# A change to a kernel

A Trainium2 kernel in raw Bass. Each change is traced through the code before it is run; then its result is given, and at the end why.

## The inputs

From the reference program:

~~~python
kernel_name = 'mk_gps_d2_gnn_r8_85b6b7'
~~~

The reference program's inputs, by name, type and shape:

~~~text
x: float32 [1250, 768]
src: int32 [20000]
dst: int32 [20000]
L0_gnn_W: float32 [768, 768]
L0_gnn_b: float32 [768]
L0_mix_proj: float32 [256, 64]
L0_mix_ln1_g: float32 [768]
L0_mix_ln1_b: float32 [768]
L0_mix_ln2_g: float32 [768]
L0_mix_ln2_b: float32 [768]
L0_mix_W1: float32 [768, 384]
L0_mix_b1: float32 [384]
L0_mix_W2: float32 [384, 768]
L0_mix_b2: float32 [768]
L0_ffn_router_w: float32 [8, 768]
L0_ffn_w_fc: float32 [8, 768, 384]
L0_ffn_b_fc: float32 [8, 384]
L0_ffn_w_proj: float32 [8, 384, 768]
L0_ffn_b_proj: float32 [8, 768]
L1_gnn_W1: float32 [768, 256]
L1_gnn_a_src1: float32 [4, 64]
L1_gnn_a_dst1: float32 [4, 64]
L1_gnn_b1: float32 [256]
L1_gnn_W2: float32 [256, 256]
L1_gnn_a_src2: float32 [1, 256]
L1_gnn_a_dst2: float32 [1, 256]
L1_gnn_b2: float32 [256]
L1_gnn_Wm1: float32 [256, 256]
L1_gnn_bm1: float32 [256]
L1_gnn_Wm2: float32 [256, 768]
L1_gnn_bm2: float32 [768]
L1_mix_w_qkv: float32 [768, 2304]
L1_mix_w_proj: float32 [768, 768]
L1_mix_ln_in_g: float32 [768]
L1_mix_ln_in_b: float32 [768]
L1_mix_ln_out_g: float32 [768]
L1_mix_ln_out_b: float32 [768]
L1_ffn_Wg: float32 [768, 4]
L1_ffn_bg: float32 [4]
L1_ffn_W1: float32 [4, 768, 384]
L1_ffn_b1: float32 [4, 384]
L1_ffn_W2: float32 [4, 384, 768]
L1_ffn_b2: float32 [4, 768]
~~~

## The kernel

This version passes the check below. Parts that the changes do not touch are left out, as marked.

~~~python
from contextlib import ExitStack
import concourse.bass as bass
from concourse import mybir
F32 = mybir.dt.float32
BF16 = mybir.dt.bfloat16
F16 = mybir.dt.float16
I32 = mybir.dt.int32
U32 = mybir.dt.uint32
U16 = mybir.dt.uint16
ALU = mybir.AluOpType
ACT = mybir.ActivationFunctionType
AX = mybir.AxisListType
N, D = 1250, 768
PT = 125
NT = N // PT
KD = D // 128
HALF = D // 2
# ... lines 18 to 26 left out
HEADS0, DH0, M0 = 12, 64, 256
F0, EXP0 = 384, 8
KF = F0 // 128
# ... lines 30 to 38 left out
    def __init__(self, eng, sem, base=0):
        self.eng, self.sem, self.base, self.n = eng, sem, base, 0
# ... lines 41 to 44 left out
class Kit:
    def sem(self, name):
        self.sems.append(self.nc.alloc_semaphore(name=name))
        return self.sems[-1]
# ... lines 49 to 161 left out
class EdgePlaces:
    def __init__(self, nc, k, a, ctx):
        sb = lambda n, sh, d=F32: ctx.enter_context(nc.sbuf_tensor(n, sh, d))
        self.k, self.a = k, a
        self.loaded, self.steps, self.filled, self.cleared = (
            k.sem(f"edges_{n}") for n in ("loaded", "steps", "filled", "cleared"))
# ... lines 168 to 175 left out
    def clear(self, sp):
        sp.wait_ge(self.loaded, 2 * BOTH)
# ... lines 178 to 180 left out
    def keys(self, dve):
# ... lines 182 to 184 left out
        dve.wait_ge(self.loaded, 2 * BOTH)
# ... lines 186 to 202 left out
def ffn_and_counts(nc, k, a):
    split, iotas, zeroed, looped, hot, counted, kept, added, totalled, degreed, rooted = (
        k.sem(f"count_{s}") for s in ("split", "iota", "zeroed", "looped", "hot", "counted", "kept", "added", "totalled",
                                      "degreed", "rooted"))
    stats, aggregated, deviation, inverse, normal, turned, stored = (
        k.sem(f"ln2_{s}") for s in ("stats", "aggr", "std", "rstd", "normal", "turned", "stored"))
    weights, made, hidden, out, taken, biases, steps, rested = (
        k.sem(f"ffn0_{s}") for s in ("weights", "made", "hidden", "out", "taken", "biases", "steps", "rested"))
    k.features_back = k.lasting_sem("features_back")
    RING, UPS = 2 * EPER, 3 * KF
    with ExitStack() as ctx:
        sb = lambda n, sh, d=F32: ctx.enter_context(nc.sbuf_tensor(n, sh, d))
        A, B, G = sb("ffn0_w1", [128, KD, F0]), sb("ffn0_w2", [128, KF, D]), sb("ffn0_h", [128, KF, N])
# ... lines 216 to 223 left out
        root, half = sb("gcn_root", [PT, NT]), NT // 2
        bank = lambda p, n: k.PS[0:PT, 4 + p % 4, 0:n]
        with nc.Block() as block:
# ... lines 227 to 245 left out
            def _(pe):
# ... lines 247 to 260 left out
                def turn(t):
# ... lines 262 to 267 left out
                    mm.then_inc(turned, 1)
# ... lines 269 to 309 left out
            def _(act):
                def keep(g):
                    if g >= 2:
                        act.wait_ge(added, g - 1)
# ... lines 314 to 317 left out
                def fold(t):
                    act.wait_ge(turned, t + 1)
# ... lines 320 to 333 left out
                def deviate(i):
                    tiles = slice(half * i, half * (i + 1))
                    act.wait_ge(aggregated, half * (i + 1))
# ... lines 337 to 345 left out
                for t in range(NT):
                    act.activation(k.CT[:, t, t * PT:(t + 1) * PT], k.ident[0:PT, 0:PT], ACT.Copy).then_inc(looped, 1)
# ... lines 348 to 364 left out
            def _(dve):
# ... lines 366 to 372 left out
                def add(g):
                    tile = dve.value_load(k.ETILE[0:1, g:g + 1], min_val=0, max_val=NT - 1)
                    dve.wait_ge(kept, 3 * (g + 1))
                    if g:
                        dve.wait_ge(added, g)
                    rows = k.CT[:, bass.ds(tile, 1), :].rearrange("p o n -> p (o n)")
                    dve.tensor_tensor(rows, part[:, g % 2, :], rows, ALU.add).then_inc(added, 1)
                def normalise(t):
                    if t >= 3:
                        dve.wait_ge(turned, t - 2)
                    dve.tensor_scalar(H[:, t % 3, :], k.XN[:, t, :], mv[:, t, 0:1], rstd[:, t:t + 1],
                                      ALU.subtract, ALU.mult).then_inc(normal, 1)
                def rest(t):
                    link = Chain(dve, steps, 1 + t)
                    link(dve.tensor_tensor(k.X[:, t, :], k.X[:, t, :], bb[:], ALU.add))
                    dve.tensor_tensor(k.X[:, t, :], k.X[:, t, :], k.XN[:, t, :], ALU.add).then_inc(rested, 1)
                def take(t):
                    dve.wait_ge(out, t + 1)
                    dve.wait_ge(rested, t + 1)
                    dve.tensor_tensor(halves(k.X[:, t, :]), pair_bank(k, t), halves(k.X[:, t, :]), ALU.add).then_inc(taken, 1)
# ... lines 393 to 402 left out
                def measure(i):
# ... lines 404 to 406 left out
                    dve.wait_ge(stats, 2 * half * (i + 1))
                    for t in range(half * i, half * (i + 1)):
                        dve.bn_aggr(mv[:, t, :], st[:, t, :, :]).then_inc(aggregated, 1)
                def invert(i):
                    tiles = slice(half * i, half * (i + 1))
                    dve.wait_ge(aggregated, half * (i + 1))
# ... lines 413 to 460 left out
                dve.wait_ge(added, EGROUPS)
# ... lines 462 to 471 left out
                dve.reciprocal(k.dinv[:], root[:]).then_inc(rooted, 1)
DOWN_COUNTS = tuple(range(25 + 3 * t, min(28 + 3 * t, EGROUPS)) for t in range(6)) + ((),) * 4
assert DOWN_COUNTS[5][-1] == EGROUPS - 1
STARTS = ((0, 2), (2, 4), (4, NT))
SQUARES = {5: (0, 1), 6: (2, 3), 7: (4, 5), 8: (6, 7), 9: (8, 9)}
def opening(nc, k, a):
    stats, aggregated, root0, root1, small, normal, turned, stored = (
# ... lines 479 to 487 stand in the diff
        W, HS, F = sb("W", [128, KD, D]), sb("HS", [PT, 4, D]), sb("F", [128, 2, KD, PT])
        st, mv, std0, std1, r0, r01 = sb("st", [PT, NT, 2, 6]), sb("mv", [PT, NT, 2]), *(
            sb(n, [PT, NT]) for n in ("std0", "std1", "r0", "r01"))
        gc, gb, squares, pdup = sb("gc", [128, 2, KD]), sb("gb", [PT, 2, D]), sb("squares", [PT, 2, D]), sb("pdup", [128, 2, 2, DH0])
        edges = EdgePlaces(nc, k, a, ctx)
        col = lambda ap: ap.rearrange("p (t o) -> p t o", o=1)
        by_head = lambda ap: ap.rearrange("p (h d) -> p h d", d=DH0)
        pair = lambda t: k.PS[0:PT, 2 + 2 * (t % 2):4 + 2 * (t % 2), 0:HALF]
        with nc.Block() as block:
            @block.sync
            def _(sp):
# ... lines 499 to 502 left out
                for i, v in enumerate(("L0_mix_ln1_g", "L0_mix_ln1_b")):
                    send(sp, gb[:, i, :], spread(a[v], D), affine)
                for j in range(2):
                    sp.dma_start(pdup[:, :, j, :], a["L0_mix_proj"].rearrange("(c p) d -> p c d", p=128)).then_inc(loaded, 16)
                edges.clear(sp)
                for i in range(NT // 2):
                    sp.wait_ge(taken, 2 * i + 2)
# ... lines 510 to 516 stand in the diff
            @block.tensor
            def _(pe):
                def features(t):
                    if t == 0:
                        pe.wait_ge(weights, 16)
                    pe.wait_ge(stored, t + 1)
                    if t >= 2:
                        pe.wait_ge(taken, t - 1)
# ... lines 525 to 529 left out
                for t in range(NT):
# ... lines 531 to 533 left out
                    for c in range(KD):
                        mm = pe.transpose(k.PS[:, c // 3, (c % 3) * PT:(c % 3 + 1) * PT],
                                          k.XN[:, t, c * 128:(c + 1) * 128], k.ident[0:PT, 0:PT])
                    mm.then_inc(turned, 1)
# ... lines 538 to 541 left out
                    if t == 5:
                        pe.wait_ge(loaded, 32)
                        for c in range(2):
                            mm = pe.transpose(k.PS[:, 7, c * 128:(c + 1) * 128],
                                              pdup[:, c, :, :].rearrange("p a d -> p (a d)"), k.ident[:])
                        mm.then_inc(proj_turned, 1)
                features(NT - 1)
            @block.scalar
            def _(act):
# ... lines 551 to 562 left out
                with nc.allow_non_contiguous_dma(reason="one gain or shift per partition"):
                    for i, v in enumerate(("L0_mix_ln1_g", "L0_mix_ln1_b")):
                        act.dma_start(gc[:, i, :], a[v].rearrange("(k p) -> p k", p=128)).then_inc(folds, 16)
                roots(0)
                act.wait_ge(folds, 32)
                for t in range(NT):
                    act.wait_ge(turned, t + 1)
# ... lines 570 to 582 left out
                    for i in SQUARES.get(t, ()):
                        act.wait_ge(rows, i + 1)
                        if i >= 2:
                            act.wait_ge(summed, i - 1)
                        act.activation(by_head(squares[:, i % 2, :]), k.HV[:, i, :, 0:DH0], ACT.Square).then_inc(squared, 1)
                take(NT - 1)
            @block.vector
            def _(dve):
                def heads(t):
                    dve.tensor_tensor(k.HV[:, t, :, 0:DH0], by_head(k.XN[:, t, :]), by_head(gb[:, 0, :]), ALU.mult)\
                        .then_inc(gained, 1)
                    dve.wait_ge(gained, t + 1)
                    dve.tensor_tensor(k.HV[:, t, :, 0:DH0], k.HV[:, t, :, 0:DH0], by_head(gb[:, 1, :]), ALU.add)\
                        .then_inc(rows, 1)
                def plain_rows(t):
                    dve.wait_ge(turned, t + 1)
                    dve.wait_ge(gained, t + 1)
                    dve.tensor_scalar(k.XN[:, t, :], k.X[:, t, :], mv[:, t, 0:1], r0[:, t:t + 1],
                                      ALU.subtract, ALU.mult).then_inc(plain, 1)
                def sums(t):
                    dve.wait_ge(squared, t + 1)
                    dve.tensor_reduce(k.DG[:, t, :], by_head(squares[:, t % 2, :]), AX.X, ALU.add).then_inc(summed, 1)
                link = Chain(dve, small)
                def normalise(g):
                    lo, hi = STARTS[g]
                    for t in range(lo, hi):
                        if t % 2 == 0:
                            dve.wait_ge(k.x_loaded[t // 2], BOTH)
                        for h in range(2):
                            dve.bn_stats(st[:, t, h, :], k.X[:, t, h * HALF:(h + 1) * HALF]).then_inc(stats, 1)
# ... lines 613 to 624 left out
                    for t in range(lo, hi):
                        dve.tensor_scalar(k.XN[:, t, :], k.X[:, t, :], mv[:, t, 0:1], r01[:, t:t + 1],
                                          ALU.subtract, ALU.mult).then_inc(normal, 1)
                normalise(0)
                edges.keys(dve)
                normalise(1)
                normalise(2)
                edges.bins.count(dve)
                dve.wait_ge(normal, NT)
                dve.wait_ge(affine, 2 * BOTH)
                for t in range(3):
# ... lines 636 to 652 stand in the diff
                for t in range(7, NT):
                    plain_rows(t)
                dve.wait_ge(summed, NT)
                dve.tensor_scalar(k.DG[:], k.DG[:], 0.5 * SC0 * SC0, None, ALU.mult).then_inc(summed, 1)
def gcn(nc, k, a, load_more, route):
    opened, saved, evens, odds, summed, added = (
        k.sem(f"gcn_{s}") for s in ("opened", "saved", "evens", "odds", "summed", "added"))
    HS, dinv = k.XN, k.dinv
    with ExitStack() as ctx:
        block_of = ctx.enter_context(nc.sbuf_tensor("gcn_block", [PT, 2, NT, PT], F32))
        with nc.Block() as block:
# ... lines 664 to 670 left out
            def _(pe):
                route.gate_tensor(pe)
                for d in range(NT):
                    pe.wait_ge(opened, d + 1)
                    if d >= 2:
                        pe.wait_ge(added, d - 1)
# ... lines 677 to 686 left out
                    mm.then_inc(summed, 1)
# ... lines 688 to 694 left out
            def _(act):
                def open_block(d):
                    if d >= 2:
                        act.wait_ge(summed, d - 1)
# ... lines 699 to 717 left out
            def _(dve):
# ... lines 719 to 722 left out
                for t in range(NT):
                    dve.wait_ge(summed, t + 1)
                    dve.scalar_tensor_tensor(out=halves(k.X[:, t, :]), in0=pair_bank(k, t), scalar=dinv[:, t:t + 1],
                                             in1=halves(k.X[:, t, :]), op0=ALU.mult, op1=ALU.add).then_inc(added, 1)
                    dve.wait_ge(added, t + 1)
                    route.statistics(dve, t)
                    if t >= 2:
                        route.choose(dve, t - 2)
                    route.normalise(dve, t)
                route.choose(dve, NT - 2)
                route.choose(dve, NT - 1)
# ... lines 734 to 753 stand in the diff
        TOP = k.PS[0:PT, 7, 254:256]
        place = lambda h: h % 4
        score_bank = lambda p, g, i: (2 * (g % 2) if p == 0 else 0) + i
        with nc.Block() as block:
            if background is not None:
                @block.gpsimd
                def _(pool):
# ... lines 761 to 766 left out
            def _(pe):
                def score(p, g):
                    if p > 0:
                        pe.wait_ge(s["q"], 2 * G5 * p + 2 * g)
                    elif g >= 2:
                        pe.wait_ge(s["q"], 2 * (g - 1))
                    for t in (2 * g, 2 * g + 1):
# ... lines 774 to 780 stand in the diff
                    for i in range(2):
                        mm = pe.transpose(PEAKS[:, i, :], pk[:, i:i + 1], k.ident[0:PT, 0:PT])
                    mm.then_inc(s["peakT"], 1)
                def spread_tops(p):
                    pe.wait_ge(s["top"], p + 1)
                    pe.matmul(TOP, k.ones[0:1, 0:PT], g1[:], start=True, stop=True).then_inc(s["spread"], 1)
                def turn_q(h, g):
                    n = G5 * h + g
                    if n >= 2:
                        pe.wait_ge(s["qt"], n - 1)
                    for m in range(2):
                        for i in range(2):
                            mm = pe.transpose(k.PS[:, 2 + n % 2, (2 * m + i) * PT:(2 * m + i + 1) * PT],
                                              QE[:, place(h), 2 * g + i, m * 128:(m + 1) * 128], k.ident[0:PT, 0:PT])
# ... lines 795 to 808 stand in the diff
                    pe.wait_ge(s["qt"], G5 * (h + 1))
                    if h >= 1:
                        pe.wait_ge(s["tmp"], h)
                    for b, (lo, n) in enumerate(CHUNKS):
                        for m in range(2):
                            mm = pe.matmul(OUT(b, n), CX[:, m, :], QT[:, h % 2, m, lo:lo + n], start=(m == 0), stop=(m == 1))
                    mm.then_inc(s["ot"], 1)
                def turn_output(h):
                    pe.wait_ge(s["otT"], h + 1)
                    for t in range(NT):
                        mm = pe.transpose(NUM[:, t // 5, t % 5, :], OT[:, t * PT:(t + 1) * PT],
                                          k.ident[0:DH0 + 1, 0:DH0 + 1])
                    mm.then_inc(s["num"], 1)
                for g in range(G5):
                    score(0, g)
                turn_peaks(0)
                for p in range(PAIRS):
                    more = p < PAIRS - 1
                    pe.wait_ge(s["q"], 2 * G5 * (p + 1))
                    for i in range(2):
                        h = 2 * p + i
                        for g in range(G5):
# ... lines 831 to 845 left out
                turn_context(HEADS0 - 1)
                attend(HEADS0 - 1)
                turn_output(HEADS0 - 1)
            @block.scalar
            def _(act):
                def exps(p, g):
                    for i in range(2):
                        act.wait_ge(s["bias"], 2 * G5 * p + 2 * g + i + 1)
# ... lines 854 to 858 left out
                def keep_turned(h, g):
                    n = G5 * h + g
                    act.wait_ge(s["turned"], n + 1)
                    act.activation(QT[:, h % 2, :, 2 * g * PT:(2 * g + 2) * PT],
                                   k.PS[:, 2 + n % 2, 0:4 * PT].rearrange("p (m n) -> p m n", m=2),
                                   ACT.Identity, bias=eps[:]).then_inc(s["qt"], 1)
                def decay(h):
                    act.wait_ge(s["shift"], h // 2 + 1)
                    if h >= 1:
                        act.wait_ge(s["kp"], G5 * h)
                    act.activation(SK[:], RM[:, place(h), :], ACT.Exp, scale=SC, bias=NK[:, h % 2:h % 2 + 1])\
                        .then_inc(s["decay"], 1)
                def store_context(h):
                    act.wait_ge(s["ctx"], h + 1)
                    act.activation(CT1[:], CTX, ACT.Copy).then_inc(s["ct"], 1)
                def keep_context(h):
                    act.wait_ge(s["ctT"], h + 1)
                    act.activation(CX[:], CTXT, ACT.Copy).then_inc(s["cx"], 1)
                def keep_output(h):
                    act.wait_ge(s["ot"], h + 1)
                    for b, (lo, n) in enumerate(CHUNKS):
                        ins = act.activation(OT[:, lo:lo + n], OUT(b, n), ACT.Copy)
                    ins.then_inc(s["otT"], 1)
# ... lines 882 to 884 left out
                act.wait_ge(s["eps"], 1)
                for g in range(G5):
                    exps(0, g)
                for p in range(PAIRS):
                    for i in range(2):
                        h = 2 * p + i
                        for g in range(G5):
# ... lines 892 to 894 left out
                            if p < PAIRS - 1 and (i, g) in AHEAD:
# ... lines 896 to 901 left out
                keep_context(HEADS0 - 1)
                keep_output(HEADS0 - 1)
            @block.vector
            def _(dve):
                def biases(p, g):
                    dve.wait_ge(s["u"], G5 * p + g + 1)
                    for i in range(2):
                        h = 2 * p + i
                        rm = RM[:, place(h), 2 * g:2 * g + 2]
                        dve.tensor_reduce(rm, U(score_bank(p, g, i)), AX.X, ALU.max).then_inc(s["max"], 1)
                        dve.wait_ge(s["max"], 2 * G5 * p + 2 * g + i + 1)
# ... lines 913 to 916 left out
                        if g == G5 - 1:
                            dve.reduce_max(pk[:, i:i + 1], RM[:, place(h), :], AX.X).then_inc(s["peak"], 1)
                def top(p):
                    dve.wait_ge(s["peakT"], p + 1)
                    dve.tensor_reduce(g1[:].rearrange("p (a o) -> p a o", o=1), PEAKS, AX.X, ALU.max).then_inc(s["top"], 1)
                def shift(p):
                    dve.wait_ge(s["spread"], p + 1)
                    dve.tensor_scalar(NK[:], TOP, -SC, None, ALU.mult).then_inc(s["shift"], 1)
                def keys(h, part):
                    if part == 0:
                        dve.wait_ge(s["decay"], h + 1)
                        if h >= 1:
                            dve.wait_ge(s["ctx"], h)
# ... lines 930 to 935 stand in the diff
                        .then_inc(s["rden"], 1)
                    dve.wait_ge(s["rden"], h + 1)
                    dve.tensor_tensor(TM[:].rearrange("p (b c) d -> p b c d", b=2), NUM[:, :, :, 0:DH0],
                                      RD[:].rearrange("p (b c o) -> p b c o", b=2, o=1).to_broadcast([PT, 2, 5, DH0]),
                                      ALU.mult).then_inc(s["tmp"], 1)
                    dve.wait_ge(s["tmp"], h + 1)
# ... lines 942 to 947 stand in the diff
                for p in range(PAIRS):
                    dve.wait_ge(s["q"], 2 * G5 * (p + 1))
                    for i in range(2):
                        h = 2 * p + i
                        for g in range(G5):
                            if i == 0 and g == 0:
                                shift(p)
                            if p < PAIRS - 1 and (i, g) in AHEAD:
# ... lines 956 to 965 stand in the diff
        sb = lambda n, sh: ctx.enter_context(nc.sbuf_tensor(f"{name}_{n}", sh, F32))
        self.k, self.weights, self.func, self.src, self.chunks = k, (w1, b1, w2, b2), func, src, chunks
        self.loaded, self.made, self.stored, self.out, self.added, self.rested = (
            k.sem(f"{name}_{s}") for s in ("loaded", "hidden", "stored", "out", "added", "rested"))
        self.outs = hidden // 128
        self.A, self.B = sb("w1", [128, chunks, hidden]), sb("w2", [128, self.outs, D])
        self.ba, self.bb, self.G = sb("b1", [128, self.outs]), sb("b2", [PT, D]), sb("h", [128, self.outs, N])
    def load(self, sp):
        w1, b1, w2, b2 = self.weights
        sp.dma_start(self.A[:], chunks_of(w1)).then_inc(self.loaded, 16)
        sp.dma_start(self.ba[:], b1.rearrange("(k p) -> p k", p=128)).then_inc(self.loaded, 16)
        sp.dma_start(self.B[:], chunks_of(w2)).then_inc(self.loaded, 16)
        send(sp, self.bb, spread(b2, D), self.loaded)
    def arrived(self, sp):
        sp.wait_ge(self.loaded, 48 + BOTH)
    def up(self, pe):
        pe.wait_ge(self.loaded, 48 + BOTH)
# ... lines 983 to 990 left out
    def scalar(self, act):
        act.wait_ge(self.loaded, 48 + BOTH)
# ... lines 993 to 997 left out
    def down(self, pe, t):
        if t == 0:
            pe.wait_ge(self.stored, self.outs * len(CHUNKS))
        if t >= 2:
            pe.wait_ge(self.added, t - 1)
# ... lines 1003 to 1007 left out
    def vector(self, dve, t):
        k = self.k
        if t == 0:
            dve.wait_ge(self.loaded, 48 + BOTH)
            for i in range(NT):
                dve.tensor_tensor(k.X[:, i, :], k.X[:, i, :], self.bb[:], ALU.add).then_inc(self.rested, 1)
        dve.wait_ge(self.out, t + 1)
        dve.wait_ge(self.rested, t + 1)
        dve.tensor_tensor(halves(k.X[:, t, :]), pair_bank(k, t), halves(k.X[:, t, :]), ALU.add).then_inc(self.added, 1)
        dve.wait_ge(self.added, t + 1)
class RowRouter:
    TURN, SCORE = 4, 6
    def __init__(self, nc, k, name, gate, gate_bias, experts, top, transposed, ctx):
        sb = lambda n, sh, d=F32: ctx.enter_context(nc.sbuf_tensor(f"{name}_{n}", sh, d))
        self.k, self.gate, self.gate_bias, self.experts, self.top = k, gate, gate_bias, experts, top
# ... lines 1023 to 1027 left out
        (self.loaded, self.gates, self.counted, self.aggregated, self.deviation, self.inverse, self.normal,
         self.turned, self.stored, self.scored, self.copied, self.back, self.padded, self.logits, self.best, self.chosen) = (
            k.sem(f"{name}_{n}") for n in ("loaded", "gates", "counted", "aggr", "std", "rstd", "normal", "turned",
                                           "stored", "scored", "copied", "back", "padded", "logits", "best", "chosen"))
        self.kept = [k.sem(f"{name}_kept{i}") for i in range(2)]
        self.loads = 16 * (1 + (gate_bias is not None))
    def load(self, sp):
        if self.transposed:
            sp.dma_start(self.gr[:], self.gate).then_inc(self.loaded, 16)
        else:
            sp.dma_start(self.G[:], chunks_of(self.gate)).then_inc(self.loaded, 16)
        if self.gate_bias is not None:
            sp.dma_start(self.bg[:], spread(self.gate_bias, self.experts)).then_inc(self.loaded, 16)
# ... lines 1041 to 1051 left out
    def gate_tensor(self, pe):
        k, experts = self.k, self.experts
        pe.wait_ge(self.loaded, self.loads)
# ... lines 1055 to 1059 left out
    def gate_vector(self, dve):
# ... lines 1061 to 1066 left out
        dve.wait_ge(self.loaded, self.loads)
    def statistics(self, dve, t):
        k = self.k
        for h in range(2):
            dve.bn_stats(k.ST[:, t, h, :], k.X[:, t, h * HALF:(h + 1) * HALF]).then_inc(self.counted, 1)
# ... lines 1072 to 1077 left out
    def normalise(self, dve, t):
# ... lines 1079 to 1081 left out
        if t >= 2:
            dve.wait_ge(self.turned, t - 1)
# ... lines 1084 to 1086 left out
    def turn(self, pe, t):
# ... lines 1088 to 1094 left out
        mm.then_inc(self.turned, 1)
    def store(self, act, t):
        k = self.k
        act.wait_ge(self.turned, t + 1)
# ... lines 1099 to 1103 left out
    def score(self, pe, t):
# ... lines 1105 to 1108 left out
        if t:
            pe.wait_ge(self.copied, t)
# ... lines 1111 to 1114 left out
    def copy(self, act, t):
# ... lines 1116 to 1119 left out
        act.activation(self.L8[0:experts, :], k.PS[0:experts, self.SCORE, 0:PT], ACT.Copy).then_inc(self.copied, 1)
    def turn_back(self, pe, t):
        k, experts = self.k, self.experts
        pe.wait_ge(self.copied, t + 1)
# ... lines 1124 to 1148 left out
class Bins:
    def __init__(self, nc, k, name, ids, columns, bins, group, groups, POS, BG, bank, ctx):
        sb = lambda n, sh, d=F32: ctx.enter_context(nc.sbuf_tensor(f"{name}_{n}", sh, d))
        self.k, self.ids, self.columns, self.bins, self.group, self.groups = k, ids, columns, bins, group, groups
        self.POS, self.BG, self.bank = POS, BG, bank
        self.steps, self.counted, self.summed, self.read, self.positioned = (
            k.sem(f"{name}_{s}") for s in ("steps", "counted", "summed", "read", "positioned"))
        self.most = -(-columns * PT // group)
        self.hot, self.scan, self.zero = (sb(n, [PT, bins, columns]) for n in ("hot", "scan", "zero"))
        self.base, self.own, self.ng, self.cum, self.off = (sb(n, [PT, bins]) for n in ("base", "own", "ng", "cum", "off"))
# ... lines 1159 to 1165 left out
        k, ids, columns, bins, hot, scan, zero, base, own = (
            self.k, self.ids, self.columns, self.bins, self.hot, self.scan, self.zero, self.base, self.own)
# ... lines 1168 to 1180 left out
    def put(self, dve):
        k, columns, bins, group, most, link = self.k, self.columns, self.bins, self.group, self.most, self.link
        hot, scan, zero, base, ng, cum, off = self.hot, self.scan, self.zero, self.base, self.ng, self.cum, self.off
        more, place, POS = self.more, self.place, self.POS
        before, tot = self.sums[:, 0, :], self.sums[:, 1, :]
        over_cols = lambda ap: ap.rearrange("p (b o) -> p b o", o=1).to_broadcast([PT, bins, columns])
        dve.wait_ge(self.summed, 1)
# ... lines 1188 to 1213 left out
    def tensor(self, pe):
# ... lines 1215 to 1217 left out
        pe.matmul(k.PS[0:PT, self.bank, 64:64 + bins], k.ones[0:PT, 0:PT], self.own[:], start=True, stop=True)\
            .then_inc(self.summed, 1)
        pe.wait_ge(self.read, 1)
class SlotList:
    READY = 3
    def __init__(self, k, name, place, columns, groups, top, LT, TG, bank, hot, room):
        self.k, self.place, self.columns, self.groups, self.top = k, place, columns, groups, top
        self.LT, self.TG, self.bank, self.hot = LT, TG, bank, hot
        self.steps, self.lanes, self.valued, self.listed, self.taken, self.ready = (
            k.sem(f"{name}_{s}") for s in ("steps", "lanes", "valued", "listed", "taken", "ready"))
# ... lines 1228 to 1234 left out
    def vector(self, dve):
        k, columns, groups, top = self.k, self.columns, self.groups, self.top
# ... lines 1237 to 1282 left out
def experts_mlp(nc, k, name, b1, w2, b2, experts, top, W1, w1_loaded, W2, w2_loaded, out):
# ... lines 1284 to 1295 left out
    with ExitStack() as ctx:
        sb = lambda n, sh: ctx.enter_context(nc.sbuf_tensor(f"{name}_{n}", sh, F32))
# ... lines 1298 to 1303 left out
        XT, GT = cut(first, 2 * D, KD, PT), cut(first, 2 * D + KD * PT, KF, PT)
        Y, BR, HB = cut(second, 0, 2, D), cut(second, 2 * D, 2, D), second[:, 4 * D:4 * D + F0]
# ... lines 1306 to 1310 left out
        with nc.Block() as block:
# ... lines 1312 to 1427 left out
            def _(act):
                act.preload_act_table(ACT.Gelu)
                def rows(g, j):
# ... lines 1431 to 1459 left out
            def _(dve):
# ... lines 1461 to 1480 left out
                def rows(g, j):
# ... lines 1482 to 1486 left out
                    summed = dve.tensor_tensor(halves(Y[:, j % 2, :]), k.PS[0:PT, 5:7, 0:HALF], halves(BR[:, j % 2, :]),
# ... lines 1488 to 1502 left out
def front(nc, k, a, hx, AS8, RUN, W, kvS, W2, GT):
# ... lines 1504 to 1509 left out
    loaded, loaded2, affine, vectors, vectors2, key_weights, value_weights, back, far_made = (
        k.sem(f"front_{n}") for n in ("loaded", "loaded2", "affine", "vectors", "vectors2", "key_weights", "value_weights", "back", "far"))
    stats, aggregated, root4, root5, small, normal, turned, stored, dotted = (
        k.sem(f"front_{n}") for n in ("stats", "aggr", "root4", "root5", "small", "normal", "turned", "stored", "dotted"))
    features, kept, one, absents, run = (k.sem(f"front_{n}") for n in ("features", "kept", "one", "absent", "run"))
    keys, squared, copied, rooted, inverse, values, multiplied, summed = (
# ... lines 1516 to 1518 left out
    with ExitStack() as ctx:
        sb = lambda n, sh, d=F32: ctx.enter_context(nc.sbuf_tensor(f"front_{n}", sh, d))
# ... lines 1521 to 1530 left out
        with nc.Block() as block:
# ... lines 1532 to 1554 left out
            def _(pe):
# ... lines 1556 to 1563 left out
                def rows(t, weights, bank, ready):
# ... lines 1565 to 1763 left out
        sb = lambda n, sh: ctx.enter_context(nc.sbuf_tensor(f"{name}_{n}", sh, F32))
# ... lines 1765 to 1834 left out
def attention(nc, k, a, hx, AS8, RUN, W, kvS, W2, GT):
# ... lines 1836 to 1838 left out
    kv_turned, kv_kept, queries, squared, bare, stats, aggregated, small, rooted, normal, turned, stored = (
        k.sem(f"query_{n}") for n in ("kv_turned", "kv_kept", "made", "squared", "bare", "stats", "aggr", "small", "rooted",
                                      "normal", "turned", "stored"))
    affine, proj_weights, projected, added = (k.sem(f"proj_{n}") for n in ("affine", "weights", "made", "added"))
    biases, taken, cols, inverted, rows, opened, normed, related = (
        k.sem(f"gat1_{n}") for n in ("biases", "taken", "cols", "inverted", "rows", "opened", "normed", "related"))
    wide_bias, made2, kept2, absents2, run2, ends, out2, tidy, row_turned, row_kept, far_made, ones = (
        k.sem(f"gat2_{n}") for n in ("bias", "made", "kept", "absent", "run", "ends", "out", "tidy", "row_turned", "row_kept",
                                     "far", "ones"))
    with ExitStack() as ctx:
        sb = lambda n, sh, d=F32: ctx.enter_context(nc.sbuf_tensor(f"attention_{n}", sh, d))
# ... lines 1850 to 1856 left out
        sums, tmp = RUN[0:width + 1, 2, :], RUN[0:width, 3, :]
# ... lines 1858 to 1864 left out
        with nc.Block() as block:
# ... lines 1866 to 1894 left out
            def _(pe):
# ... lines 1896 to 1999 left out
                pe.wait_ge(ones, 1)
                for q in range(parts):
                    for t in range(NT):
# ... lines 2003 to 2009 left out
                        mm.then_inc(g2.summed, 1)
# ... lines 2011 to 2019 left out
                for t in range(NT):
                    if t == 0:
                        pe.wait_ge(tidy, 2 * parts)
                        pe.wait_ge(added, NT)
# ... lines 2024 to 2030 left out
            def _(act):
                def square(q):
                    act.wait_ge(queries, q + 1)
                    if q >= 2:
                        act.wait_ge(turned, q - 1)
                    act.activation(halves(A[:, q % 2, :]), pair, ACT.Square, accum_out=ss[:, q:q + 1]).then_inc(squared, 1)
# ... lines 2037 to 2040 left out
                def store(q):
                    act.wait_ge(turned, q + 1)
# ... lines 2043 to 2047 left out
                def take(h):
                    act.wait_ge(g1.summed, NT * (h + 1))
# ... lines 2050 to 2054 left out
                def finish(h):
                    act.wait_ge(normed, h + 1)
                    at = width * (h % 2)
                    act.activation(GT[at:at + width, h // 2, :], tmp, ACT.Relu, bias=bc[:, h:h + 1]).then_inc(related, 1)
# ... lines 2059 to 2064 left out
                act.wait_ge(affine, 32)
# ... lines 2066 to 2104 left out
            def _(dve):
                def bare_rows(q):
                    dve.wait_ge(squared, q + 1)
# ... lines 2108 to 2126 left out
                def share(h):
                    dve.wait_ge(opened, 16 * (h + 1))
                    dve.tensor_tensor(tmp, sums[0:width, :], tmp, ALU.mult).then_inc(normed, 1)
                def add(t):
                    dve.wait_ge(projected, t + 1)
                    dve.tensor_tensor(halves(k.X[:, t, :]), last, halves(k.X[:, t, :]), ALU.add).then_inc(added, 1)
# ... lines 2133 to 2142 left out
                def finish(q):
                    link = Chain(dve, ends, 2 * q)
                    dve.wait_ge(g2.summed, NT * (q + 1))
# ... lines 2146 to 2166 left out
                dve.wait_ge(turned, 1)
# ... lines 2168 to 2185 left out
                dve.wait_ge(g1.summed, heads * NT)
                dve.memset(hx2[:, :, HID:HID + 1], 1.0).then_inc(ones, 1)
# ... lines 2188 to 2213 left out
def experts_layer(nc, k, name, experts, top, b1, w2, b2, W1, w1_loaded, out):
    with nc.sbuf_tensor(f"{name}_W2", [128, experts, KF, D], F32) as W2:
        experts_mlp(nc, k, name, b1, w2, b2, experts, top, W1, w1_loaded, W2, k.sem(f"{name}_w2_loaded"), out)
    k.recycle()
def program(nc, a, out):
    with ExitStack() as ctx:
        sb = lambda n, s, d=F32: ctx.enter_context(nc.sbuf_tensor(n, s, d))
        k = Kit()
        k.nc, k.sems = nc, []
        k.PS = ctx.enter_context(nc.psum_tensor("PS", [128, 8, 512], F32))
        k.X = sb("X", [PT, NT, D])
# ... lines 2225 to 2228 left out
        k.ident, k.ones = sb("ident", [128, 128]), sb("ones", [128, 128])
        k.iota = sb("iota", [PT, 64])
        k.iota8, k.before = k.iota[:, 0:8], sb("before", [PT, PT])
        k.scrap = sb("scrap", [1, 8])
        k.ln_eps, k.ST = sb("ln_eps", [128, 1]), sb("ST", [PT, NT, 2, 6])
        epsd = k.sem("eps_made")
# ... lines 2235 to 2238 left out
        k.x_loaded = [k.sem(f"x_loaded{i}") for i in range(NT // 2)]
        setup(nc, k, a)
        def first_weights(c, name, experts, side):
            return (c.enter_context(nc.sbuf_tensor(f"{name}_W1", [128, experts, KD, F0], F32, side=side)),
                    k.lasting_sem(f"{name}_w1_loaded"))
        k.dinv = sb("dinv", [PT, NT])
        rows, counts, last = ExitStack(), ExitStack(), ExitStack()
        with ExitStack() as ce:
            k.KEY, k.EPOS = (ce.enter_context(nc.sbuf_tensor(n, [PT, EC], U32)) for n in ("KEY", "EPOS"))
            k.ETILE = ce.enter_context(nc.sbuf_tensor("ETILE", [PT, EGROUPS], I32))
            k.WORDS = ce.enter_context(nc.sbuf_tensor("edge_words", [PT, EGROUPS, EPER], U32))
            k.XN = rows.enter_context(nc.sbuf_tensor("XN_layer0", [PT, NT, D], F32, side="right"))
# ... lines 2251 to 2258 stand in the diff
                    favor(nc, k, a, background=lambda pool: scatter_edges(pool, k, 1))
                k.CT = counts.enter_context(nc.sbuf_tensor("CT", [PT, NT, N], U16, side="right"))
                ffn_and_counts(nc, k, a)
        k.recycle()
        with ExitStack() as cw:
            W1, w1_loaded = first_weights(cw, "moe0", EXP0, "left")
            with rows, counts, ExitStack() as c2:
                route = RowRouter(nc, k, "moe0_rt", a["L0_ffn_router_w"], None, EXP0, 2, True, c2)
# ... lines 2267 to 2271 left out
        with nc.sbuf_tensor("GT", [128, 2, N], F32) as GT:
            with ExitStack() as c1:
                tile = lambda n, sh, d=F32: c1.enter_context(nc.sbuf_tensor(n, sh, d))
                k.FT, k.CT = tile("FT_layer1", [128, KD, N]), tile("CTb", [PT, NT, N], U16)
                hx, AS8 = tile("hx", [PT, NT, HEADS1, HID // HEADS1 + 1]), tile("AS8", [PT, NT, 2 * HEADS1])
                RUN, W = tile("RUN", [128, HEADS1, N]), tile("mixer_W", [128, KD, D])
# ... lines 2278 to 2291 left out
def kernel(**inputs):
# ... lines 2293 to 2301 left out
    out = nc.dram_tensor("out", (N, D), F32, kind="ExternalOutput").ap()
    Kit.rows_dram = nc.dram_tensor("normal_rows", (N, D), F32, kind="Internal").ap()
    Kit.x_rows = nc.dram_tensor("x_rows", (N, D), F32, kind="Internal").ap()
    Kit.y_rows = nc.dram_tensor("y_rows", (2 * N, D), F32, kind="Internal").ap()
    Kit.edge_list = nc.dram_tensor("edge_list", (EGROUPS * EGROUP, 1), U32, kind="Internal").ap()
    Kit.features = nc.dram_tensor("gcn_features", (N, D), F32, kind="Internal").ap()
    Kit.arm_rows = {n: nc.dram_tensor(f"{n}_rows", (2 * h, N), F32, kind="Internal").ap() for n, h in (("arms1", HEADS1), ("arms2", 1))}
    Kit.inverse_rows = nc.dram_tensor("inverse_rows", (HEADS1, N), F32, kind="Internal").ap()
    Kit.counts = nc.dram_tensor("counts", (PT, NT, N), U16, kind="Internal").ap()
# ... lines 2311 to 2313 left out
~~~

## The check

Each version is built for the chip and then run in the instruction-level simulator with its race detector on. The run must end, and the outputs must be finite and agree with the reference within bounds. A version can fail by a data race, a semaphore race, a deadlock, NaN or inf, wrong values, a read of memory that it has not written, or a refusal by the build. The simulator fills memory that was never written with NaN and refuses most reads of bytes that still belong to an earlier tile. The race detector takes semaphore waits and drains, with what follows from them, as order. Queue order serves between TensorE's matmuls and transposes, except in the row-tile case below; on another engine it does not order a compute instruction's write after an earlier compute instruction's read, whatever the distance. It also counts as data races, when nothing orders them, two engines on one PSUM bank and 32-partition quadrant, reads included; two matmuls from different row tiles of one tiling mode into one bank and quadrant; and two Pool instructions in which different Q7 cores both read or both write the same 16 partitions, the cores being counted from each operand's start partition. A wait on an engine's compute instruction covers its earlier compute instructions. Most reads of SBUF or PSUM bytes last written under another tensor's name are refused, padding included.

## Change 1, to the kernel above

~~~diff
--- before.py
+++ after.py
@@ -479,9 +479,9 @@
         k.sem(f"ln0_{s}") for s in ("stats", "aggr", "root0", "root1", "small", "normal", "turned", "stored"))
     weights, made, taken = (k.sem(f"features_{s}") for s in ("weights", "made", "taken"))
     kept = k.features_kept = [k.lasting_sem(f"features_kept{i}") for i in range(2)]
-    folds, affine, gained, rows, plain, squared, summed, ones = (
-        k.sem(f"heads_{s}") for s in ("folds", "affine", "gained", "rows", "plain", "squared", "summed", "ones"))
-    loaded, proj_turned, copied = (k.sem(f"proj_{s}") for s in ("loaded", "turned", "copied"))
+    folds, affine, gained, rows, plain, squared, summed = (
+        k.sem(f"heads_{s}") for s in ("folds", "affine", "gained", "rows", "plain", "squared", "summed"))
+    loaded, proj_turned = (k.sem(f"proj_{s}") for s in ("loaded", "turned"))
     k.edges_placed = k.lasting_sem("edges_placed")
     with ExitStack() as ctx:
         sb = lambda n, sh: ctx.enter_context(nc.sbuf_tensor(f"open_{n}", sh, F32))
@@ -510,7 +510,6 @@
                     send(sp, rows_of(k.features)[:, 2 * i:2 * i + 2, :], HS[:, 2 * (i % 2):2 * (i % 2) + 2, :], kept[i % 2])
             @block.gpsimd
             def _(pool):
-                pool.memset(k.HV[:, :, :, DH0:DH0 + 1], 1.0).then_inc(ones, 1)
                 pool.wait_ge(edges.cleared, BOTH)
                 pool.wait_ge(edges.bins.positioned, 1)
                 scatter_edges(pool, k, 0)
@@ -636,17 +635,13 @@
                     heads(t)
                 edges.bins.put(dve)
                 edges.bins.owners(dve)
-                dve.memset(k.proj[:], 0.0).then_inc(copied, 1)
                 for t in range(3, 7):
                     heads(t)
                 for t in range(7, NT):
                     heads(t)
                     sums(t - 7)
                 dve.wait_ge(proj_turned, 1)
-                dve.wait_ge(copied, 1)
-                for j in range(2):
-                    half = slice(DH0 * j, DH0 * (j + 1))
-                    dve.tensor_copy(k.proj[half, j, :], k.PS[half, 7, 0:M0]).then_inc(copied, 1)
+                dve.tensor_copy(k.proj[:], k.PS[:, 7, 0:M0])
                 for t in range(NT - 7, NT):
                     sums(t)
                     plain_rows(t - (NT - 7))
@@ -734,20 +729,22 @@
                 route.finish(dve)
 def favor(nc, k, a, background=None):
     names = ("u", "max", "bias", "peak", "peakT", "top", "spread", "shift", "decay", "q", "kp", "turned", "qt", "ctx", "ct",
-             "ctT", "cx", "ot", "otT", "num", "rden", "tmp", "added", "eps")
+             "ctT", "cx", "ot", "otT", "num", "rden", "tmp", "added", "eps", "ks", "twin")
     s = {n: k.sem(f"fav_{n}") for n in names}
     SC, G5, PAIRS = SC0, NT // 2, HEADS0 // 2
     AHEAD = ((0, 0), (0, 2), (0, 4), (1, 1), (1, 2))
     with ExitStack() as ctx:
         sb = lambda n, sh: ctx.enter_context(nc.sbuf_tensor(n, sh, F32))
         QE, KP, QT = sb("fav_QE", [PT, 4, NT, M0]), sb("fav_KP", [PT, NT, M0]), sb("fav_QT", [128, 2, 2, N])
-        CT1, OT, CX, eps = sb("fav_CT", [DH0 + 1, M0]), sb("fav_OT", [DH0 + 1, N]), sb("fav_CX", [128, 2, DH0 + 1]), sb("fav_eps", [128, 1])
+        KS = sb("fav_KS", [PT, M0])
+        CT1, OT, CX, eps = sb("fav_CT", [128, M0]), sb("fav_OT", [DH0 + 1, N]), sb("fav_CX", [128, 2, DH0 + 1]), sb("fav_eps", [128, 1])
         RM, NB, SK = sb("fav_RM", [PT, 4, NT]), sb("fav_NB", [PT, 4, NT]), sb("fav_SK", [PT, NT])
         pk, g1, NK = sb("fav_pk", [PT, 2]), sb("fav_g1", [1, 2]), sb("fav_NK", [PT, 2])
+        twin = sb("fav_twin", [128, DH0])
         RD, TM = sb("fav_RD", [PT, NT]), sb("fav_TM", [PT, NT, DH0])
         U = lambda bank: k.PS[0:PT, bank, :].rearrange("p (c m) -> p c m", c=2)
         NUM = k.PS[0:PT, 4:6, 0:5 * (DH0 + 1)].rearrange("p b (c m) -> p b c m", c=5)
-        CTX = k.PS[0:DH0 + 1, 6, 0:M0]
+        CTX = k.PS[:, 6, 0:M0]
         CTXT = k.PS[:, 6, 256:256 + 2 * (DH0 + 1)].rearrange("p (m d) -> p m d", m=2)
         OUT = lambda b, n: k.PS[0:DH0 + 1, 4 + b, 0:n] if b < 2 else k.PS[0:DH0 + 1, 7, 256:256 + n]
         PEAKS = k.PS[0:1, 7, 0:256].rearrange("p (a n) -> p a n", a=2)[:, :, 0:PT]
@@ -774,7 +771,7 @@
                         for i in range(2):
                             half = slice(DH0 * i, DH0 * (i + 1))
                             mm = pe.matmul(U(score_bank(p, g, i))[:, t % 2, :], k.FT[half, p, t * PT:(t + 1) * PT],
-                                           k.proj[half, i, :], start=True, stop=True)
+                                           k.proj[half, :], start=True, stop=True)
                     mm.then_inc(s["u"], 1)
                 def turn_peaks(p):
                     pe.wait_ge(s["peak"], 2 * p + 2)
@@ -795,14 +792,20 @@
                     mm.then_inc(s["turned"], 1)
                 def context(h):
                     for t in range(NT):
-                        if t in (0, 4, 7):
-                            pe.wait_ge(s["kp"], G5 * h + {0: 3, 4: 4, 7: 5}[t])
-                        mm = pe.matmul(CTX, k.HV[:, t, h, :], KP[:, t, :], start=(t == 0), stop=(t == NT - 1))
+                        if t in (0, 4, 6):
+                            pe.wait_ge(s["kp"], G5 * h + {0: 3, 4: 4, 6: 5}[t])
+                        half = slice(DH0 * (t % 2), DH0 * (t % 2 + 1))
+                        mm = pe.matmul(CTX[half, :], k.HV[:, t, h, :], KP[:, t, :], start=(t < 2), stop=(t >= NT - 2))
                     mm.then_inc(s["ctx"], 1)
                 def turn_context(h):
                     pe.wait_ge(s["ct"], h + 1)
+                    pe.wait_ge(s["ks"], h + 1)
+                    pe.wait_ge(s["twin"], 2)
                     for m in range(2):
-                        mm = pe.transpose(CTXT[:, m, :], CT1[:, m * 128:(m + 1) * 128], k.ident[0:DH0 + 1, 0:DH0 + 1])
+                        pe.matmul(CTXT[:, m, 0:DH0], CT1[:, m * 128:(m + 1) * 128], twin[:], start=True, stop=True)
+                    for m in range(2):
+                        mm = pe.matmul(CTXT[:, m, DH0:DH0 + 1], KS[:, m * 128:(m + 1) * 128], k.ones[0:PT, 0:1],
+                                       start=True, stop=True)
                     mm.then_inc(s["ctT"], 1)
                 def attend(h):
                     pe.wait_ge(s["cx"], h + 1)
@@ -930,6 +933,11 @@
                     for t in range(*((0, 4), (4, 7), (7, 10))[part]):
                         ins = dve.tensor_scalar(KP[:, t, :], QE[:, place(h), t, :], SK[:, t:t + 1], EPS0, ALU.mult, ALU.add)
                     ins.then_inc(s["kp"], 3 if part == 0 else 1)
+                def key_sums(h):
+                    dve.wait_ge(s["kp"], G5 * (h + 1))
+                    if h >= 1:
+                        dve.wait_ge(s["ctT"], h)
+                    dve.tensor_reduce(KS[:], KP[:].rearrange("p t m -> p m t"), AX.X, ALU.add).then_inc(s["ks"], 1)
                 def finish(h):
                     dve.wait_ge(s["num"], h + 1)
                     dve.reciprocal(RD[:].rearrange("p (b c o) -> p b c o", b=2, o=1), NUM[:, :, :, DH0:DH0 + 1])\
@@ -942,6 +950,9 @@
                     xs = k.XN[:, :, h * DH0:(h + 1) * DH0]
                     dve.tensor_tensor(xs, xs, TM[:], ALU.add).then_inc(s["added"], 1)
                 dve.memset(eps[:], EPS0).then_inc(s["eps"], 1)
+                for i in range(2):
+                    half = slice(DH0 * i, DH0 * (i + 1))
+                    dve.tensor_copy(twin[half, :], k.ident[half, half]).then_inc(s["twin"], 1)
                 for g in range(G5):
                     biases(0, g)
                 top(0)
@@ -956,10 +967,11 @@
                                 biases(p + 1, AHEAD.index((i, g)))
                             if g >= 2:
                                 keys(h, g - 2)
+                        if p < PAIRS - 1 and i == 1:
+                            top(p + 1)
+                        key_sums(h)
                         if h >= 1:
                             finish(h - 1)
-                        if p < PAIRS - 1 and i == 1:
-                            top(p + 1)
                 finish(HEADS0 - 1)
 class Mlp:
     def __init__(self, nc, k, name, w1, b1, func, w2, b2, src, chunks, hidden, ctx):
@@ -2251,8 +2263,8 @@
             with ExitStack() as c1:
                 k.FT = c1.enter_context(nc.sbuf_tensor("FT_layer0", [128, KD, N], F32))
                 with ExitStack() as c2:
-                    k.HV = c2.enter_context(nc.sbuf_tensor("HV", [PT, NT, HEADS0, DH0 + 1], F32))
-                    k.proj = c2.enter_context(nc.sbuf_tensor("proj", [128, 2, M0], F32))
+                    k.HV = c2.enter_context(nc.sbuf_tensor("HV", [PT, NT, HEADS0, DH0], F32))
+                    k.proj = c2.enter_context(nc.sbuf_tensor("proj", [128, M0], F32))
                     k.DG = c2.enter_context(nc.sbuf_tensor("DG", [PT, NT, HEADS0], F32))
                     opening(nc, k, a)
                     k.words_loaded = k.sem("words_loaded")
~~~

### Trace

1. The hunks, in order.
 - `opening`, semaphores: `ones` and `copied` are dropped.
 - `opening`, Pool: the memset of column `DH0` of `k.HV` is dropped.
 - `opening`, DVE: the memset of `k.proj`, the wait on `copied` and the two half copies become one `dve.tensor_copy(k.proj[:], k.PS[:, 7, 0:M0])` with no increment.
 - `favor`, setup: semaphores `ks` and `twin`, buffers `KS` [125,256] and `twin` [128,64] are new; `CT1` has 128 partitions; `CTX` covers 128 partitions of bank 6.
 - `score`: the moving operand is `k.proj[half, :]`.
 - `context`: even t goes to partitions 0-63 and odd t to 64-127; the third wait moves from t=7 to t=6.
 - `turn_context`: two matmuls against `twin` and two against `k.ones`, with waits on `ks` and `twin`.
 - DVE: `key_sums` and the `twin` copies are new; `top(p + 1)` now precedes `finish(h - 1)`.
 - `program`: `HV` and `proj` shrink.

2. Projection values. `pdup[:, c, :, :]` holds chunk c twice side by side, so its transpose puts the 64 projection rows at partitions 0-63 and again at 64-127 of bank 7, columns 0-255 for c=0,1. The old copy took `PS[half, 7]` into `proj[half, j]`, and `score` read `proj[half, i]` with the same half. The new whole copy gives the same bytes at `proj[half, :]`. The write is fp32 into SBUF, and every partition is written.

3. Does the copy without an increment lose an order? The printed lines hold only one wait on `copied`, on DVE, between the memset and the copies; the memset is gone. The reader, `score`, is in another Block, as before. The later `sums` increment `summed`, and `dve.wait_ge(summed, NT)` covers earlier DVE instructions, this copy included. The order to the next Block never rested on `copied`.

4. Is column `DH0` of `HV` still needed? The printed writers use `0:DH0`, which is now the whole last axis, and `context` reads all 64. No printed line waits on `ones`. The Pool queue now begins with `pool.wait_ge(edges.cleared, BOTH)`, which needs nothing from the memset.

5. Context accumulation. `k.HV[:, t, h, :]` is a [125,64] stationary operand and `KP[:, t, :]` is [125,256], giving 64 partitions by 256 columns. The output starts at partition 0 or 64, a legal column tile. t=0 starts the lower half and t=1 the upper. The Trainium skill's PSUM page says `first_mm` clears bits only in the 32-partition quadrants written, so t=1 clears quadrants 2 and 3 and leaves the sum of t=0 alone. t=2..9 accumulate, and t=8,9 close the groups. Contraction always starts at row 0, so there are no differing row tiles.

6. Waits on `kp`. Parts cover tiles 0-3, 4-6 and 7-9 with increments 3, 1, 1. For h=0 the waits are 3 at t=0, 4 at t=4 and 5 at t=6. Tile 6 is ready at 4, so 5 is merely early, and it covers tiles 7-9. For h=11 the last wait is 60, the final count.

7. `turn_context` values. `CT1[:, m*128:(m+1)*128]` transposed times `twin` gives, for column d, CT1[d] + CT1[64+d], because `twin[half]` is `ident[half, half]`, a 64-identity in each half. That is even tiles plus odd tiles. `KS` sums KP over ten tiles, and the matmul with `k.ones[0:PT, 0:1]` sums 125 partitions. This equals the old row 64, since 10 × 125 = 1250 has no padding. Outputs are columns 0-63 and 64 of each 65-wide group, so the whole read by `keep_context` is written. Each matmul has start=True and contributes alone, so cleared bits in bank 6 lose nothing.

8. First writes. `CT1` gets all 128 partitions, since both halves of `CTX` are written before `ctx` rises. `KS` is guarded by `ks >= h+1`. `twin` has two increments and PE waits for 2. `CTX` now reaches partitions 65-127 of bank 6, which `CTXT` already shared. The PE order against `keep_context` is in omitted lines, but quadrants 0-2 already needed that same order.

9. Does `key_sums` read finished keys? `dve.wait_ge(s["kp"], G5 * (h + 1))` follows all three `keys(h, ...)` calls of g=2,3,4, so the count is 5(h+1). The KP RAW is ordered.

10. Is KP overwritten while `key_sums` still reads it? `keys(h+1, 0)` waits on `decay` and `ctx`, and neither names `ks`. DVE queue order does not serve here, so a wait or an explicit drain must cover the reduction. For h>=1, `finish(h - 1)` follows: its reciprocal increments `rden` and `dve.wait_ge(s["rden"], ...)` covers the earlier reduction. For h=0 there is no `finish`. In head 1 at g=1, (1,1) is in `AHEAD`, so `biases(1, 3)` runs a reduction that increments `max` and waits on it, before `keys(1, 0)` at g=2. That self-wait covers `key_sums(0)`. For h=11 no later keys exist.

11. KS reuse. `key_sums(h)` waits `ctT >= h`, raised by the last matmul of `turn_context(h - 1)`; matmuls complete in program order. So the PE reads of KS are over.

12. Can the new waits form a cycle? `turn_context(h-1)` needs `ks >= h`, from the end of head h-1 on DVE. `key_sums(h)` needs `turn_context(h-1)`. The passing code likely places that, with `attend(h-1)`, before `context(h)`, since `keep_context` reads bank 6 and `context` writes it. `attend(h-1)` needs `tmp >= h-1`, from `finish(h-2)`, already issued. The ahead scores need `biases`, issued inside the g loop, before `key_sums(h)`. No cycle appears.

13. Moving `top(p + 1)`. It reads `PEAKS` in bank 7, quadrant 0; `OUT(2, n)` in bank 7 is written by `attend` and read by ACT in `keep_output`. Formerly `finish(h - 1)` waited on `num`, behind `otT`, ordering this read after `keep_output(h-1)`. Now only `peakT >= p+2` precedes it. If `turn_peaks(p+1)` is queued after `turn_output(h-1)`, its `otT` wait still carries the order. A position between `attend` and the `otT` wait would already collide with the ACT read, so the passing code excludes it. A position ahead of `attend(h-1)` would expose `top` to the PE write. The deciding PE lines are left out. The peaks need the last ahead score, at (1,2), so a late position is natural, but it is not shown.

14. Would the earlier `top` deadlock? It needs the peaks from `biases(p+1, 4)` at g=2 and PE progress through head h, whose `attend` needs `finish(h-2)`, not `finish(h-1)`. The g1 overwrite is safe, since `shift(p)` already waited on `spread`.

15. Space. HV gives back 480 bytes per partition and proj 1024; KS adds 1024 and twin 256; CT1 keeps its width. The net is 224 bytes less. Two semaphores leave `opening` and two join `favor`.

16. Weighing. No certain fault was found. The riskiest new access is the `key_sums` read of KP against the next head's keys, closed by the `rden` self-wait and, for head 0, the `max` self-wait. What stays open is the bank 7 read of the moved `top`, which rests on omitted PE order. The forecast is a pass, with a PSUM data race as the next possibility.

Verdict before the run: it passes the check (chance of passing: 80 in 100).

### Result

The version passed the check. It also gave the right result on a Trainium2 chip.

## Why change 1 passed

A near version was refused by the build:

~~~text
AssertionError: ran out of SBUF while allocating tensor fav_TM (dt.float32[125, 10, 64]); need 2560B, have 2264B (base=196360, top=198624)
  line 2327, in kernel: program(nc, a, out)
  line 2275, in program: favor(nc, k, a, background=lambda pool: scatter_edges(pool, k, 1))
  line 748, in favor: RD, TM = sb("fav_RD", [PT, NT]), sb("fav_TM", [PT, NT, DH0])
  line 741, in <lambda>: sb = lambda n, sh: ctx.enter_context(nc.sbuf_tensor(n, sh, F32))
~~~

From that version to this one:

~~~diff
--- before.py
+++ after.py
@@ -482,5 +482,5 @@
     folds, affine, gained, rows, plain, squared, summed = (
         k.sem(f"heads_{s}") for s in ("folds", "affine", "gained", "rows", "plain", "squared", "summed"))
-    loaded, proj_turned, copied = (k.sem(f"proj_{s}") for s in ("loaded", "turned", "copied"))
+    loaded, proj_turned = (k.sem(f"proj_{s}") for s in ("loaded", "turned"))
     k.edges_placed = k.lasting_sem("edges_placed")
     with ExitStack() as ctx:
@@ -636,5 +636,4 @@
                 edges.bins.put(dve)
                 edges.bins.owners(dve)
-                dve.memset(k.proj[:], 0.0).then_inc(copied, 1)
                 for t in range(3, 7):
                     heads(t)
@@ -643,8 +642,5 @@
                     sums(t - 7)
                 dve.wait_ge(proj_turned, 1)
-                dve.wait_ge(copied, 1)
-                for j in range(2):
-                    half = slice(DH0 * j, DH0 * (j + 1))
-                    dve.tensor_copy(k.proj[half, j, :], k.PS[half, 7, 0:M0]).then_inc(copied, 1)
+                dve.tensor_copy(k.proj[:], k.PS[:, 7, 0:M0])
                 for t in range(NT - 7, NT):
                     sums(t)
@@ -776,5 +772,5 @@
                             half = slice(DH0 * i, DH0 * (i + 1))
                             mm = pe.matmul(U(score_bank(p, g, i))[:, t % 2, :], k.FT[half, p, t * PT:(t + 1) * PT],
-                                           k.proj[half, i, :], start=True, stop=True)
+                                           k.proj[half, :], start=True, stop=True)
                     mm.then_inc(s["u"], 1)
                 def turn_peaks(p):
@@ -2269,5 +2265,5 @@
                 with ExitStack() as c2:
                     k.HV = c2.enter_context(nc.sbuf_tensor("HV", [PT, NT, HEADS0, DH0], F32))
-                    k.proj = c2.enter_context(nc.sbuf_tensor("proj", [128, 2, M0], F32))
+                    k.proj = c2.enter_context(nc.sbuf_tensor("proj", [128, M0], F32))
                     k.DG = c2.enter_context(nc.sbuf_tensor("DG", [PT, NT, HEADS0], F32))
                     opening(nc, k, a)
~~~

The version holds because the space for `KS` and `twin` is paid for. `KS` adds 1024 bytes per partition and `twin` adds 256. `HV` without its 65th column gives back 10 × 12 × 4 = 480. The near version had these changes but kept `proj` at `[128, 2, M0]`, a net growth of 800 bytes. Its message reports that `fav_TM` needs 2560 bytes from base 196360 with top 198624, so 2264 are left and 296 are missing.

The deciding line is `nc.sbuf_tensor("proj", [128, M0], F32)`, which frees 1024 bytes. By that arithmetic the base becomes 195336 and `fav_TM` ends about 700 bytes below the top.

The smaller buffer is right because the old one held zeros in half its area. `score` reads `half` of the partitions with `i` tied to that half, so `k.proj[half, :]` gives the same rows. The transposes of `pdup` write all 128 partitions of bank 7, so one `tensor_copy` fills the buffer and no memset is needed. The later `dve.wait_ge(summed, NT)` covers that copy, by the check's rule that a wait on an engine's compute instruction covers its earlier compute instructions.

The accumulation in `context` also holds: the Trainium skill's PSUM page has `first_mm` clear only the quadrants written, so t=1 on partitions 64 to 127 leaves the sum of t=0.

The trace in hindsight. The forecast was right. Step 15 closed the risk that the near version shows: -480 - 1024 + 1024 + 256 = -224 bytes, recounted. Steps 2 and 3 show why the smaller `proj` keeps its values and its order, step 5 the split accumulation, and step 10 the reuse of `KP`. Steps 8, 12 and 13 rested on left-out PE lines: the order of `context` after `keep_context`, the place of `attend(h-1)`, and the place of `turn_peaks(p+1)`. The simulator's pass settles for that check that no cycle arises and that the moved `top(p + 1)` meets no race on bank 7. The chip run gave the right result, but one right result does not prove the absence of a race there.

To carry over. When a change adds SBUF buffers to a nearly full kernel, sum the bytes per partition over every buffer added, shrunk or dropped that is live at the same time. For a buffer shrunk to make room, check that each reader still finds its values at the new index.
